# A change to a kernel

A Trainium2 kernel in Tile for eight cores. Each change is traced through the code before it is run; then its result is given, and at the end why.

## The inputs

From the reference program:

~~~python
kernel_name = 'mk_seq_postln_d1_jaxref_r4_a4bc7a'
~~~

The reference program's inputs, by name, type and shape, before any split over the cores:

~~~text
L0_attn_x: bfloat16 [8, 2048, 256]
L0_attn_W_in: bfloat16 [256, 1024]
L0_attn_conv_w: bfloat16 [512, 1, 4]
L0_attn_conv_b: bfloat16 [512]
L0_attn_W_xproj: bfloat16 [512, 33]
L0_attn_A_log: bfloat16 [512, 16]
L0_attn_D: bfloat16 [512]
L0_attn_W_out: bfloat16 [512, 256]
L0_ffn_w_gate: bfloat16 [704, 256]
L0_ffn_w_up: bfloat16 [704, 256]
L0_ffn_w_down: bfloat16 [256, 704]
~~~

## The kernel

This version passes the check below.

~~~python
import concourse.bass as bass
import concourse.tile as tile
from concourse import mybir
from concourse.masks import make_identity
ACTF = mybir.ActivationFunctionType
ALU = mybir.AluOpType
AX = mybir.AxisListType
BF = mybir.dt.bfloat16
F32 = mybir.dt.float32
F16 = mybir.dt.float16
U16 = mybir.dt.uint16
NT = 16
DI = 512
I = 704
PE_CONV = (2, 3)
FPAY = 352 + 192
def input_shard_spec():
    c = ("core_a", "core_b", "hbm")
    return {
        "L0_attn_x": (c, None, None),
        "L0_ffn_w_gate": (c, None),
        "L0_ffn_w_up": (c, None),
        "L0_ffn_w_down": (c, None),
    }
def kernel(tc, ins, outs):
    nc = tc.nc
    out = outs[0]
    x = ins["L0_attn_x"]
    groups = [list(range(8))]
    with (
        tc.sbuf_pool(name="const", bufs=1) as cp,
        tc.sbuf_pool(name="work", bufs=2) as wp,
        tc.psum_pool(name="psA", bufs=4) as psA,
        tc.psum_pool(name="psG", bufs=2) as psG,
    ):
        x_sb = cp.tile([128, NT, 256], BF, name="x_sb")
        xv = x[0].rearrange("(n p) d -> p n d", p=128)
        for q in range(4):
            eng = nc.sync if q % 2 == 0 else nc.scalar
            eng.dma_start(out=x_sb[:, q * 4:(q + 1) * 4, :], in_=xv[:, q * 4:(q + 1) * 4, :])
        win = cp.tile([128, 2, 1024], BF, name="win")
        nc.scalar.dma_start(out=win[:], in_=ins["L0_attn_W_in"].rearrange("(k p) n -> p k n", p=128))
        cw = cp.tile([128, 4, 4], BF, name="cw")
        nc.gpsimd.dma_start(out=cw[:], in_=ins["L0_attn_conv_w"].rearrange("(a p) o j -> p a (o j)", p=128))
        cbD = cp.tile([128, 2, 4], BF, name="cbD")
        nc.gpsimd.dma_start(out=cbD[:, 0, :], in_=ins["L0_attn_conv_b"].rearrange("(a p) -> p a", p=128))
        nc.gpsimd.dma_start(out=cbD[:, 1, :], in_=ins["L0_attn_D"].rearrange("(a p) -> p a", p=128))
        wgu = cp.tile([88, 2, 256], BF, name="wgu")
        nc.sync.dma_start(out=wgu[:, 0, :], in_=ins["L0_ffn_w_gate"][:, :])
        nc.sync.dma_start(out=wgu[:, 1, :], in_=ins["L0_ffn_w_up"][:, :])
        wdn = cp.tile([32, 704], BF, name="wdn")
        nc.sync.dma_start(out=wdn[:], in_=ins["L0_ffn_w_down"][:, :])
        wx = cp.tile([128, 4, 33], BF, name="wx")
        nc.gpsimd.dma_start(out=wx[:], in_=ins["L0_attn_W_xproj"].rearrange("(a p) n -> p a n", p=128))
        wout = cp.tile([128, 4, 256], BF, name="wout")
        nc.sync.dma_start(out=wout[:], in_=ins["L0_attn_W_out"].rearrange("(a p) n -> p a n", p=128))
        ident = cp.tile([128, 128], BF, name="ident")
        make_identity(nc, ident[:])
        mhalf = cp.tile([128, 4], F32, name="mhalf")
        nc.gpsimd.memset(mhalf[:], -0.5)
        cwf = cp.tile([128, 4, 4], F32, name="cwf")
        nc.vector.tensor_copy(cwf[:], cw[:])
        cbDf = cp.tile([128, 2, 4], F32, name="cbDf")
        nc.vector.tensor_copy(cbDf[:], cbD[:])
        warm = psG.tile([128, 1024], F32, name="warm", tag="g")
        for _ in range(24):
            nc.tensor.matmul(warm[:, :128], lhsT=ident[:], rhs=ident[:], start=True, stop=True)
        dgc = cp.tile([128, 4, 4, 128], BF, name="dgc")
        dgD = cp.tile([128, 4, 128], BF, name="dgD")
        for a in range(4):
            for j in range(4 if a in PE_CONV else 0):
                nc.gpsimd.tensor_scalar(dgc[:, a, j, :], ident[:], cwf[:, a, j:j + 1], None, op0=ALU.mult)
            nc.gpsimd.tensor_scalar(dgD[:, a, :], ident[:], cbDf[:, 1, a:a + 1], None, op0=ALU.mult)
        xT = cp.tile([128, 2, 2048], BF, name="xT")
        for c in range(4):
            p = psA.tile([128, 2, 512], BF, name="pxT", tag="a")
            for k in range(2):
                for u in range(4):
                    nc.tensor.transpose(p[:, k, u * 128:(u + 1) * 128],
                                        x_sb[:, c * 4 + u, k * 128:(k + 1) * 128], ident[:])
            nc.vector.tensor_copy(xT[:, :, c * 512:(c + 1) * 512], p[:])
        def quant_rows(src, P, nb, dst, tag):
            am = wp.tile([P, nb], F32, name="am" + tag)
            nc.vector.tensor_reduce(am[:], src, axis=AX.X, op=ALU.max, apply_absolute_value=True)
            sc = wp.tile([P, nb], F32, name="sc" + tag)
            nc.vector.tensor_scalar(sc[:], am[:], 1.0 / 6.0, 1e-12, op0=ALU.mult, op1=ALU.max)
            rs = wp.tile([P, nb], F32, name="rs" + tag)
            nc.vector.tensor_scalar(rs[:], sc[:], 16384.0, None, op0=ALU.mult)
            s2 = wp.tile([P, nb], F32, name="s2" + tag)
            nc.vector.tensor_copy(s2[:], rs[:])
            nc.vector.reciprocal(rs[:], rs[:])
            q = wp.tile([P, nb, 16], F16, name="q" + tag)
            nc.vector.tensor_tensor(q[:], src, rs[:].unsqueeze(2).broadcast_to([P, nb, 16]), op=ALU.mult)
            qu = q[:].bitcast(U16)
            nc.vector.tensor_scalar(qu, qu, 255.0, None, op0=ALU.add)
            nc.vector.tensor_scalar(qu, qu, 0xFE00, None, op0=ALU.bitwise_and)
            nc.vector.tensor_tensor(dst, q[:], s2[:].unsqueeze(2).broadcast_to([P, nb, 16]), op=ALU.mult)
        wguq = cp.tile([88, 2, 16, 16], BF, name="wguq")
        for w in range(2):
            quant_rows(wgu[:, w, :].rearrange("p (b j) -> p b j", j=16), 88, 16,
                       wguq[:, w].rearrange("p j b -> p b j"), "g")
        wdnq = cp.tile([32, 16, 44], BF, name="wdnq")
        quant_rows(wdn[:].rearrange("p (b j) -> p b j", j=16), 32, 44,
                   wdnq[:].rearrange("p j b -> p b j"), "d")
        mine = cp.tile([128, FPAY], BF, name="mine")
        nc.vector.memset(mine[:], 0.0)
        pt = psA.tile([128, 1024], BF, name="pt", tag="a")
        wguf = wguq[:].rearrange("p w j b -> p w (j b)")
        wdnf = wdnq[:].rearrange("p j b -> p (j b)")
        for w in range(2):
            for k in range(2):
                o = (w * 2 + k) * 88
                nc.tensor.transpose(pt[:, o:o + 88], wguf[:, w, k * 128:(k + 1) * 128], ident[:88, :88])
        for kk in range(6):
            n = 128 if kk < 5 else 64
            o = 352 + kk * 32
            nc.tensor.transpose(pt[:n, o:o + 32], wdnf[:, kk * 128:kk * 128 + n], ident[:32, :32])
        nc.vector.tensor_copy(mine[:, :352 + 160], pt[:, :352 + 160])
        nc.vector.tensor_copy(mine[:64, 352 + 160:], pt[:64, 352 + 160:FPAY])
        wall = cp.tile([128, 8, FPAY], BF, name="wall")
        with tc.collective(replica_groups=groups, shared_outs=[wall[:]], sems=1, stream="w") as cc:
            (recv,) = cc.sems
            inc = cc.remote_dma_broadcast_einops(wall[:], mine[:], remote_sem=recv, repeat="R p f -> S p R f")
            cc.wait_inc(recv, inc, acquire=[wall[:]])
        xp = cp.tile([128, 4, 2056], BF, name="xp", tag="R0")
        xc = cp.tile([128, 4, 2048], BF, name="xc")
        sz = cp.tile([128, 4, 2048], BF, name="sz")
        xct = cp.tile([128, NT, 512], BF, name="xct", tag="R1")
        ssm = cp.tile([128, NT, 33], F32, name="ssm")
        nc.gpsimd.memset(xp[:, :, 0:3], 0.0)
        def inproj(col0, h):
            p = psG.tile([128, 1024], F32, name="pin", tag="g")
            for s in range(2):
                for k in range(2):
                    t0 = h * 1024 + s * 512
                    nc.tensor.matmul(p[:, s * 512:(s + 1) * 512], lhsT=win[:, k, col0:col0 + 128],
                                     rhs=xT[:, k, t0:t0 + 512], start=(k == 0), stop=(k == 1))
            return p
        def xproj(a, h):
            p = inproj(a * 128, h)
            nc.scalar.copy(xp[:, a, 3 + h * 1024:3 + (h + 1) * 1024], p[:])
        def conv_pe(a, h):
            p2 = psG.tile([128, 1024], F32, name="pcv", tag="g")
            for s in range(2):
                t0 = h * 1024 + s * 512
                for j in range(4):
                    nc.tensor.matmul(p2[:, s * 512:(s + 1) * 512], lhsT=dgc[:, a, j, :],
                                     rhs=xp[:, a, t0 + j:t0 + j + 512], start=(j == 0), stop=(j == 3))
            nc.scalar.activation(xc[:, a, h * 1024:(h + 1) * 1024], p2[:], ACTF.Silu, bias=cbDf[:, 0, a:a + 1])
        def conv_dve(a, h):
            t0 = h * 1024
            acc = wp.tile([128, 1024], BF, name="cacc")
            nc.vector.tensor_scalar(acc[:], xp[:, a, t0:t0 + 1024], cwf[:, a, 0:1], None, op0=ALU.mult)
            for j in range(1, 4):
                pr = wp.tile([128, 1024], BF, name="cpr")
                nc.vector.tensor_scalar(pr[:], xp[:, a, t0 + j:t0 + j + 1024], cwf[:, a, j:j + 1], None, op0=ALU.mult)
                nc.vector.tensor_tensor(acc[:], acc[:], pr[:], op=ALU.add)
            nc.scalar.activation(xc[:, a, t0:t0 + 1024], acc[:], ACTF.Silu, bias=cbDf[:, 0, a:a + 1])
        def ssm_half(h):
            pss = psA.tile([128, 8, 33], F32, name="pss", tag="a")
            for u in range(8):
                t = h * 8 + u
                for a in range(4):
                    nc.tensor.matmul(pss[:, u, :], lhsT=xc[:, a, t * 128:(t + 1) * 128], rhs=wx[:, a, :],
                                     start=(a == 0), stop=(a == 3))
            nc.vector.tensor_copy(ssm[:, h * 8:(h + 1) * 8, :], pss[:])
        def trans_half(h):
            for u2 in range(4):
                p = psA.tile([128, 2, 512], BF, name="pxc", tag="a")
                for v in range(2):
                    t = h * 8 + u2 * 2 + v
                    for a in range(4):
                        nc.tensor.transpose(p[:, v, a * 128:(a + 1) * 128], xc[:, a, t * 128:(t + 1) * 128], ident[:])
                t = h * 8 + u2 * 2
                nc.vector.tensor_copy(xct[:, t:t + 2, :], p[:])
        def zproj(a, h):
            p = inproj(512 + a * 128, h)
            nc.scalar.activation(sz[:, a, h * 1024:(h + 1) * 1024], p[:], ACTF.Silu)
        for h in range(2):
            for a in range(4):
                xproj(a, h)
                if a in PE_CONV:
                    conv_pe(a, h)
                else:
                    conv_dve(a, h)
            if h == 1:
                for a in range(4):
                    zproj(a, 0)
            ssm_half(h)
            trans_half(h)
        delta = cp.tile([128, NT], F32, name="delta")
        nc.scalar.activation(delta[:], ssm[:, :, 0], ACTF.Softplus)
        dB = cp.tile([128, NT, 16], BF, name="dB")
        nc.vector.scalar_tensor_tensor(dB[:], ssm[:, :, 1:17], 1.0 / 2048.0,
                                       delta[:].unsqueeze(2).broadcast_to([128, NT, 16]),
                                       op0=ALU.mult, op1=ALU.mult)
        Cb = cp.tile([128, NT, 16], BF, name="Cb")
        nc.gpsimd.tensor_copy(Cb[:], ssm[:, :, 17:33])
        CT = cp.tile([16, 2048], BF, name="CT")
        for c in range(2):
            p = psA.tile([16, 1024], BF, name="pCT", tag="a")
            for u in range(8):
                nc.tensor.transpose(p[:, u * 128:(u + 1) * 128], Cb[:, c * 8 + u, :], ident[:])
            nc.vector.tensor_copy(CT[:, c * 1024:(c + 1) * 1024], p[:])
        ph = psA.tile([16, 512], F32, name="ph", tag="a")
        for t in range(NT):
            nc.tensor.matmul(ph[:], lhsT=dB[:, t, :], rhs=xct[:, t, :], start=(t == 0), stop=(t == NT - 1))
        hT = cp.tile([16, 512], BF, name="hT")
        nc.vector.tensor_copy(hT[:], ph[:])
        for a in range(4):
            zproj(a, 1)
        def quant(src, nb, dst, tag):
            am = wp.tile([128, 2, nb], F32, name="qam" + tag)
            nc.vector.tensor_reduce(am[:], src.rearrange("p u j b -> p u b j"), axis=AX.X, op=ALU.max,
                                    apply_absolute_value=True)
            sb = wp.tile([128, 2, nb], BF, name="qsb" + tag)
            nc.vector.tensor_scalar(sb[:], am[:], 16384.0 / 6.0, 16384e-12, op0=ALU.mult, op1=ALU.max)
            rb = wp.tile([128, 2, nb], BF, name="qrb" + tag)
            with nc.allow_low_precision(reason="bf16 block scale"):
                nc.vector.reciprocal(rb[:], sb[:])
            q = wp.tile([128, 2, 16, nb], F16, name="qq" + tag)
            nc.vector.tensor_tensor(q[:], src, rb[:].unsqueeze(2).broadcast_to([128, 2, 16, nb]), op=ALU.mult)
            qu = q[:].bitcast(U16)
            nc.vector.tensor_scalar(qu, qu, 255.0, None, op0=ALU.add)
            nc.vector.tensor_scalar(qu, qu, 0xFE00, None, op0=ALU.bitwise_and)
            eng = nc.gpsimd if tag == "h" else nc.vector
            eng.tensor_tensor(dst, q[:], sb[:].unsqueeze(2).broadcast_to([128, 2, 16, nb]), op=ALU.mult)
        def rstd_of(mv, tag):
            ve = wp.tile([128, 2], F32, name="ve" + tag)
            nc.vector.tensor_scalar(ve[:], mv[:, :, 1], 1e-5, None, op0=ALU.add)
            rstd = wp.tile([128, 2], F32, name="rstd" + tag)
            nc.gpsimd.tensor_tensor(rstd[:], ve[:], mhalf[:, :2], op=ALU.pow)
            nmr = wp.tile([128, 2], F32, name="nmr" + tag)
            nc.vector.scalar_tensor_tensor(nmr[:], mv[:, :, 0], -1.0, rstd[:], op0=ALU.mult, op1=ALU.mult)
            return rstd, nmr
        x1s, x1qTs, hqs, obs = {}, {}, {}, {}
        def stage_a(pr):
            t0 = pr * 256
            g = wp.tile([128, 4, 256], BF, name="g")
            for a2 in range(2):
                p = psA.tile([128, 2, 256], F32, name="py", tag="a")
                for v in range(2):
                    a = a2 * 2 + v
                    nc.tensor.matmul(p[:, v, :], lhsT=hT[:, a * 128:(a + 1) * 128], rhs=CT[:, t0:t0 + 256],
                                     start=True, stop=False)
                    nc.tensor.matmul(p[:, v, :], lhsT=dgD[:, a, :], rhs=xc[:, a, t0:t0 + 256],
                                     start=False, stop=True)
                nc.vector.tensor_tensor(g[:, a2 * 2:a2 * 2 + 2, :], p[:], sz[:, a2 * 2:a2 * 2 + 2, t0:t0 + 256], op=ALU.mult)
            p = psA.tile([128, 2, 256], F32, name="pat", tag="a")
            mv = wp.tile([128, 2, 2], F32, name="mv1")
            for v in range(2):
                for a in range(4):
                    nc.tensor.matmul(p[:, v, :], lhsT=g[:, a, v * 128:(v + 1) * 128], rhs=wout[:, a, :],
                                     start=(a == 0), stop=False)
                for k in range(2):
                    nc.tensor.matmul(p[:, v, k * 128:(k + 1) * 128], lhsT=xT[:, k, t0 + v * 128:t0 + (v + 1) * 128],
                                     rhs=ident[:], start=False, stop=(k == 1))
                st = wp.tile([128, 6], F32, name="st1")
                nc.vector.bn_stats(st[:], p[:, v, :])
                nc.vector.bn_aggr(mv[:, v, :], st[:])
            rstd, nmr = rstd_of(mv, "1")
            x1 = wp.tile([128, 2, 16, 16], BF, name="x1", bufs=4)
            for v in range(2):
                nc.scalar.activation(x1[:, v].rearrange("p j b -> p b j"),
                                     p[:, v].rearrange("p (b j) -> p b j", j=16),
                                     ACTF.Identity, scale=rstd[:, v:v + 1], bias=nmr[:, v:v + 1])
            x1s[pr] = x1
            x1q = wp.tile([128, 2, 16, 16], BF, name="x1q")
            quant(x1[:], 16, x1q[:], "x")
            x1qT = wp.tile([128, 2, 256], BF, name="x1qT", bufs=3)
            x1qTs[pr] = x1qT
            p = psA.tile([128, 2, 256], BF, name="pxq", tag="a")
            x1qf = x1q[:].rearrange("p u j b -> p u (j b)")
            for k in range(2):
                for v in range(2):
                    nc.tensor.transpose(p[:, k, v * 128:(v + 1) * 128], x1qf[:, v, k * 128:(k + 1) * 128], ident[:])
            nc.scalar.copy(x1qT[:], p[:])
        def stage_b(pr):
            x1qT = x1qTs.pop(pr)
            hh = wp.tile([128, 2, 16, 44], BF, name="hh")
            for v in range(2):
                pg = psG.tile([128, 2, 512], F32, name="pg", tag="g")
                pu = psG.tile([128, 2, 512], F32, name="pu", tag="g")
                for w, pp in ((0, pg), (1, pu)):
                    for hf in range(2):
                        for k in range(2):
                            o = w * 176 + k * 88
                            nc.tensor.matmul(pp[:, hf, :352], lhsT=x1qT[:, k, v * 128:(v + 1) * 128],
                                             rhs=wall[:, hf * 4:hf * 4 + 4, o:o + 88],
                                             start=(k == 0), stop=(k == 1))
                sg = wp.tile([128, 2, 352], BF, name="sg")
                nc.scalar.activation(sg[:], pg[:, :, :352], ACTF.Silu)
                nc.vector.tensor_tensor(
                    hh[:, v].rearrange("p j (f b) -> p f b j", f=2),
                    pu[:, :, :352].rearrange("p f (b j) -> p f b j", j=16),
                    sg[:].rearrange("p f (b j) -> p f b j", j=16), op=ALU.mult)
            hq = wp.tile([128, 2, 16, 44], BF, name="hq")
            hqs[pr] = hq
            quant(hh[:], 44, hq[:], "h")
        def stage_c(pr):
            x1 = x1s.pop(pr)
            hqf = hqs.pop(pr)[:].rearrange("p u j b -> p u (j b)")
            if pr % 2 == 0:
                obs[pr // 2] = wp.tile([128, 4, 256], BF, name="ob")
            ob = obs[pr // 2]
            mv = wp.tile([128, 2, 2], F32, name="mv2")
            r2 = wp.tile([128, 2, 256], F32, name="r2")
            for v in range(2):
                p = psA.tile([128, 6, 128], BF, name="phq", tag="a")
                for kk in range(6):
                    n = 128 if kk < 5 else 64
                    nc.tensor.transpose(p[:n, kk, :], hqf[:, v, kk * 128:kk * 128 + n], ident[:])
                hqT = wp.tile([128, 6, 128], BF, name="hqT")
                nc.scalar.copy(hqT[:, :5, :], p[:, :5, :])
                nc.scalar.copy(hqT[:64, 5, :], p[:64, 5, :])
                pd = psA.tile([128, 256], F32, name="pd", tag="a")
                for kk in range(6):
                    n = 128 if kk < 5 else 64
                    nc.tensor.matmul(pd[:], lhsT=hqT[:n, kk, :],
                                     rhs=wall[:n, :, 352 + kk * 32:352 + kk * 32 + 32],
                                     start=(kk == 0), stop=(kk == 5))
                nc.vector.tensor_tensor(r2[:, v].rearrange("p (b j) -> p b j", j=16),
                                        pd[:].rearrange("p (b j) -> p b j", j=16),
                                        x1[:, v].rearrange("p j b -> p b j"), op=ALU.add)
                st = wp.tile([128, 6], F32, name="st2")
                nc.vector.bn_stats(st[:], r2[:, v, :])
                nc.vector.bn_aggr(mv[:, v, :], st[:])
            rstd, nmr = rstd_of(mv, "2")
            for v in range(2):
                nc.gpsimd.tensor_scalar(ob[:, (pr % 2) * 2 + v, :], r2[:, v, :], rstd[:, v:v + 1], nmr[:, v:v + 1],
                                        op0=ALU.mult, op1=ALU.add)
            if pr % 2 == 0:
                return
            c = pr // 2
            every = cp.tile([128, 8, 1024], BF, name=f"every{c}", tag=f"R{c % 2}")
            with tc.collective(replica_groups=groups, shared_outs=[every[:]], sems=1, stream="o") as cc:
                (recv,) = cc.sems
                inc = cc.remote_dma_broadcast_einops(every[:], ob[:].rearrange("p u f -> p (u f)"), remote_sem=recv,
                                                     repeat="R p f -> S p R f")
                cc.wait_inc(recv, inc, acquire=[every[:]])
            for r in range(8):
                nc.sync.dma_start(out=out[r, c * 512:(c + 1) * 512, :].rearrange("(u p) f -> p u f", p=128),
                                  in_=every[:, r, :].rearrange("p (u f) -> p u f", f=256))
        NP = NT // 2
        for s in range(NP + 3):
            if s < NP:
                stage_a(s)
            if 0 <= s - 1 < NP:
                stage_b(s - 1)
            if 0 <= s - 3 < NP:
                stage_c(s - 3)
~~~

## The check

Each version is built for the chip and then run in the instruction-level simulator with its race detector on. The run must end, and the outputs must be finite and agree with the reference within bounds. A version can fail by a data race, a semaphore race, a deadlock, NaN or inf, wrong values, a read of memory that it has not written, or a refusal by the build. The simulator fills memory that was never written with NaN and refuses most reads of bytes that still belong to an earlier tile. Tile gives a tile its slot at its first write; tiles of one tag take their slots in the order in which the code first writes them, while other ready work may be reordered; a deadlock over slots is found when the kernel is built.

## Change 1, to the kernel above

~~~diff
--- before.py
+++ after.py
@@ -13,7 +13,8 @@
 DI = 512
 I = 704
 PE_CONV = (2, 3)
-FPAY = 352 + 192
+RND = 1.5 * 2.0 ** 32
+FPAY = 352 + 352
 def input_shard_spec():
     c = ("core_a", "core_b", "hbm")
     return {
@@ -99,29 +100,37 @@
         for w in range(2):
             quant_rows(wgu[:, w, :].rearrange("p (b j) -> p b j", j=16), 88, 16,
                        wguq[:, w].rearrange("p j b -> p b j"), "g")
-        wdnq = cp.tile([32, 16, 44], BF, name="wdnq")
+        wdnq = cp.tile([32, 768], BF, name="wdnq")
         quant_rows(wdn[:].rearrange("p (b j) -> p b j", j=16), 32, 44,
-                   wdnq[:].rearrange("p j b -> p b j"), "d")
+                   wdnq[:, :704].rearrange("p (j b) -> p b j", j=16), "d")
+        nc.vector.tensor_copy(wdnq[:, 704:], wdnq[:, :64])
         mine = cp.tile([128, FPAY], BF, name="mine")
-        nc.vector.memset(mine[:], 0.0)
         pt = psA.tile([128, 1024], BF, name="pt", tag="a")
         wguf = wguq[:].rearrange("p w j b -> p w (j b)")
-        wdnf = wdnq[:].rearrange("p j b -> p (j b)")
         for w in range(2):
             for k in range(2):
                 o = (w * 2 + k) * 88
                 nc.tensor.transpose(pt[:, o:o + 88], wguf[:, w, k * 128:(k + 1) * 128], ident[:88, :88])
-        for kk in range(6):
-            n = 128 if kk < 5 else 64
-            o = 352 + kk * 32
-            nc.tensor.transpose(pt[:n, o:o + 32], wdnf[:, kk * 128:kk * 128 + n], ident[:32, :32])
-        nc.vector.tensor_copy(mine[:, :352 + 160], pt[:, :352 + 160])
-        nc.vector.tensor_copy(mine[:64, 352 + 160:], pt[:64, 352 + 160:FPAY])
+        for kk in range(11):
+            o, c0 = 352 + kk * 32, (kk * 128 if kk < 6 else 64 + (kk - 6) * 128)
+            nc.tensor.transpose(pt[:, o:o + 32], wdnq[:, c0:c0 + 128], ident[:32, :32])
+        nc.vector.tensor_copy(mine[:], pt[:, :FPAY])
         wall = cp.tile([128, 8, FPAY], BF, name="wall")
         with tc.collective(replica_groups=groups, shared_outs=[wall[:]], sems=1, stream="w") as cc:
             (recv,) = cc.sems
             inc = cc.remote_dma_broadcast_einops(wall[:], mine[:], remote_sem=recv, repeat="R p f -> S p R f")
             cc.wait_inc(recv, inc, acquire=[wall[:]])
+        wgp = cp.tile([128, 4, 16, 44], BF, name="wgp")
+        wgs = wall[:, :, :352].rearrange("p (q e) (m c) -> p q e m c", e=2, c=88)
+        wgd = wgp[:].rearrange("p m j (q b) -> p m q j b", q=4)
+        def regather():
+            for q in range(4):
+                ev, od = wgs[:, q, 0], wgs[:, q, 1]
+                d = wgd[:, :, q]
+                nc.gpsimd.tensor_copy(d[:, :, :, 0:5], ev[:, :, 0:80].rearrange("p m (b j) -> p m j b", j=16))
+                nc.gpsimd.tensor_copy(d[:, :, 0:8, 5], ev[:, :, 80:88])
+                nc.gpsimd.tensor_copy(d[:, :, 8:16, 5], od[:, :, 0:8])
+                nc.gpsimd.tensor_copy(d[:, :, :, 6:11], od[:, :, 8:88].rearrange("p m (b j) -> p m j b", j=16))
         xp = cp.tile([128, 4, 2056], BF, name="xp", tag="R0")
         xc = cp.tile([128, 4, 2048], BF, name="xc")
         sz = cp.tile([128, 4, 2048], BF, name="sz")
@@ -209,34 +218,51 @@
         nc.vector.tensor_copy(hT[:], ph[:])
         for a in range(4):
             zproj(a, 1)
-        def quant(src, nb, dst, tag):
+        regather()
+        S = {}
+        def scales(src, nb, tag, st):
             am = wp.tile([128, 2, nb], F32, name="qam" + tag)
             nc.vector.tensor_reduce(am[:], src.rearrange("p u j b -> p u b j"), axis=AX.X, op=ALU.max,
                                     apply_absolute_value=True)
-            sb = wp.tile([128, 2, nb], BF, name="qsb" + tag)
+            sb = wp.tile([128, 2, nb], BF, name="qsb" + tag, bufs=3)
             nc.vector.tensor_scalar(sb[:], am[:], 16384.0 / 6.0, 16384e-12, op0=ALU.mult, op1=ALU.max)
+            st["sb" + tag] = sb
+        def fp4(src, nb, tag, st):
+            sb = st["sb" + tag]
             rb = wp.tile([128, 2, nb], BF, name="qrb" + tag)
             with nc.allow_low_precision(reason="bf16 block scale"):
                 nc.vector.reciprocal(rb[:], sb[:])
-            q = wp.tile([128, 2, 16, nb], F16, name="qq" + tag)
+            q = wp.tile([128, 2, 16, nb], F16, name="qq" + tag, bufs=3)
             nc.vector.tensor_tensor(q[:], src, rb[:].unsqueeze(2).broadcast_to([128, 2, 16, nb]), op=ALU.mult)
             qu = q[:].bitcast(U16)
-            nc.vector.tensor_scalar(qu, qu, 255.0, None, op0=ALU.add)
-            nc.vector.tensor_scalar(qu, qu, 0xFE00, None, op0=ALU.bitwise_and)
-            eng = nc.gpsimd if tag == "h" else nc.vector
-            eng.tensor_tensor(dst, q[:], sb[:].unsqueeze(2).broadcast_to([128, 2, 16, nb]), op=ALU.mult)
-        def rstd_of(mv, tag):
+            nc.vector.tensor_scalar(qu, qu, RND, RND, op0=ALU.add, op1=ALU.subtract)
+            st["q" + tag] = q
+        def rescale(nb, tag, dst, st):
+            sb, q = st.pop("sb" + tag), st.pop("q" + tag)
+            nc.gpsimd.tensor_tensor(dst, q[:], sb[:].unsqueeze(2).broadcast_to([128, 2, 16, nb]), op=ALU.mult)
+        def stats(p, tag, st):
+            mv = wp.tile([128, 2, 2], F32, name="mv" + tag)
+            for v in range(2):
+                b6 = wp.tile([128, 6], F32, name="st" + tag)
+                nc.vector.bn_stats(b6[:], p[:, v, :])
+                nc.vector.bn_aggr(mv[:, v, :], b6[:])
             ve = wp.tile([128, 2], F32, name="ve" + tag)
             nc.vector.tensor_scalar(ve[:], mv[:, :, 1], 1e-5, None, op0=ALU.add)
             rstd = wp.tile([128, 2], F32, name="rstd" + tag)
             nc.gpsimd.tensor_tensor(rstd[:], ve[:], mhalf[:, :2], op=ALU.pow)
+            st["mv" + tag], st["rstd" + tag] = mv, rstd
+        def normalise(p, tag, dst, st):
+            mv, rstd = st.pop("mv" + tag), st.pop("rstd" + tag)
             nmr = wp.tile([128, 2], F32, name="nmr" + tag)
             nc.vector.scalar_tensor_tensor(nmr[:], mv[:, :, 0], -1.0, rstd[:], op0=ALU.mult, op1=ALU.mult)
-            return rstd, nmr
-        x1s, x1qTs, hqs, obs = {}, {}, {}, {}
-        def stage_a(pr):
+            for v in range(2):
+                o, i = dst(v), p[:, v]
+                if len(o.shape) == 3:
+                    i = i.rearrange("p (b j) -> p b j", j=16)
+                nc.scalar.activation(o, i, ACTF.Identity, scale=rstd[:, v:v + 1], bias=nmr[:, v:v + 1])
+        def y_mm(st, pr):
             t0 = pr * 256
-            g = wp.tile([128, 4, 256], BF, name="g")
+            st["py"] = []
             for a2 in range(2):
                 p = psA.tile([128, 2, 256], F32, name="py", tag="a")
                 for v in range(2):
@@ -245,90 +271,83 @@
                                      start=True, stop=False)
                     nc.tensor.matmul(p[:, v, :], lhsT=dgD[:, a, :], rhs=xc[:, a, t0:t0 + 256],
                                      start=False, stop=True)
+                st["py"].append(p)
+        def y_gate(st, pr):
+            t0 = pr * 256
+            g = wp.tile([128, 4, 256], BF, name="g")
+            for a2, p in enumerate(st.pop("py")):
                 nc.vector.tensor_tensor(g[:, a2 * 2:a2 * 2 + 2, :], p[:], sz[:, a2 * 2:a2 * 2 + 2, t0:t0 + 256], op=ALU.mult)
+            st["g"] = g
+        def attn_mm(st, pr):
+            g = st.pop("g")
             p = psA.tile([128, 2, 256], F32, name="pat", tag="a")
-            mv = wp.tile([128, 2, 2], F32, name="mv1")
             for v in range(2):
+                nc.tensor.matmul(p[:, v, :], lhsT=ident[:], rhs=x_sb[:, pr * 2 + v, :], start=True, stop=False)
                 for a in range(4):
                     nc.tensor.matmul(p[:, v, :], lhsT=g[:, a, v * 128:(v + 1) * 128], rhs=wout[:, a, :],
-                                     start=(a == 0), stop=False)
-                for k in range(2):
-                    nc.tensor.matmul(p[:, v, k * 128:(k + 1) * 128], lhsT=xT[:, k, t0 + v * 128:t0 + (v + 1) * 128],
-                                     rhs=ident[:], start=False, stop=(k == 1))
-                st = wp.tile([128, 6], F32, name="st1")
-                nc.vector.bn_stats(st[:], p[:, v, :])
-                nc.vector.bn_aggr(mv[:, v, :], st[:])
-            rstd, nmr = rstd_of(mv, "1")
-            x1 = wp.tile([128, 2, 16, 16], BF, name="x1", bufs=4)
-            for v in range(2):
-                nc.scalar.activation(x1[:, v].rearrange("p j b -> p b j"),
-                                     p[:, v].rearrange("p (b j) -> p b j", j=16),
-                                     ACTF.Identity, scale=rstd[:, v:v + 1], bias=nmr[:, v:v + 1])
-            x1s[pr] = x1
-            x1q = wp.tile([128, 2, 16, 16], BF, name="x1q")
-            quant(x1[:], 16, x1q[:], "x")
-            x1qT = wp.tile([128, 2, 256], BF, name="x1qT", bufs=3)
-            x1qTs[pr] = x1qT
+                                     start=False, stop=(a == 3))
+            st["pat"] = p
+        def x1q_T(st):
             p = psA.tile([128, 2, 256], BF, name="pxq", tag="a")
-            x1qf = x1q[:].rearrange("p u j b -> p u (j b)")
+            x1qf = st.pop("x1q")[:].rearrange("p u j b -> p u (j b)")
             for k in range(2):
                 for v in range(2):
                     nc.tensor.transpose(p[:, k, v * 128:(v + 1) * 128], x1qf[:, v, k * 128:(k + 1) * 128], ident[:])
+            x1qT = wp.tile([128, 2, 256], BF, name="x1qT", bufs=3)
             nc.scalar.copy(x1qT[:], p[:])
-        def stage_b(pr):
-            x1qT = x1qTs.pop(pr)
-            hh = wp.tile([128, 2, 16, 44], BF, name="hh")
+            st["x1qT"] = x1qT
+        def gu(st, v):
+            x1qT = st["x1qT"]
+            if v == 0:
+                st["sg"] = wp.tile([128, 2, 704], BF, name="sg")
+                st["up"] = wp.tile([128, 2, 704], BF, name="up")
+            for w, key in ((0, "sg"), (1, "up")):
+                pp = psG.tile([128, 2, 512], F32, name="pg", tag="g")
+                for hf in range(2):
+                    for k in range(2):
+                        nc.tensor.matmul(pp[:, hf, :352], lhsT=x1qT[:, k, v * 128:(v + 1) * 128],
+                                         rhs=wgp[:, w * 2 + k, hf * 8:hf * 8 + 8, :],
+                                         start=(k == 0), stop=(k == 1))
+                dst = st[key][:, v].rearrange("p (f n) -> p f n", f=2)
+                if w == 0:
+                    nc.scalar.activation(dst, pp[:, :, :352], ACTF.Silu)
+                else:
+                    nc.scalar.copy(dst, pp[:, :, :352])
+        def hmul(st):
+            hh = wp.tile([128, 2, 16, 44], BF, name="hh", bufs=3)
+            nc.vector.tensor_tensor(hh[:].rearrange("p u j b -> p u (j b)"), st.pop("up")[:], st.pop("sg")[:], op=ALU.mult)
+            st["hh"] = hh
+        def hq_T(st):
+            hqf = st.pop("hq")[:].rearrange("p u j b -> p (u j b)")
+            hqT = wp.tile([128, 11, 128], BF, name="hqT")
+            p = psA.tile([128, 6, 128], BF, name="phq", tag="a")
+            nc.tensor.transpose(p[:, 0, :], hqf[:, 640:768], ident[:])
+            for kk in range(5):
+                nc.tensor.transpose(p[:, 1 + kk, :], hqf[:, kk * 128:(kk + 1) * 128], ident[:])
+            nc.scalar.copy(hqT[:, :6, :], p[:])
+            p = psA.tile([128, 5, 128], BF, name="phr", tag="a")
+            for kk in range(5):
+                nc.tensor.transpose(p[:, kk, :], hqf[:, 768 + kk * 128:896 + kk * 128], ident[:])
+            nc.scalar.copy(hqT[:, 6:, :], p[:])
+            st["hqT"] = hqT
+        def down_mm(st):
+            hqT, x1 = st.pop("hqT"), st.pop("x1")
+            p = psA.tile([128, 2, 256], F32, name="pd", tag="a")
             for v in range(2):
-                pg = psG.tile([128, 2, 512], F32, name="pg", tag="g")
-                pu = psG.tile([128, 2, 512], F32, name="pu", tag="g")
-                for w, pp in ((0, pg), (1, pu)):
-                    for hf in range(2):
-                        for k in range(2):
-                            o = w * 176 + k * 88
-                            nc.tensor.matmul(pp[:, hf, :352], lhsT=x1qT[:, k, v * 128:(v + 1) * 128],
-                                             rhs=wall[:, hf * 4:hf * 4 + 4, o:o + 88],
-                                             start=(k == 0), stop=(k == 1))
-                sg = wp.tile([128, 2, 352], BF, name="sg")
-                nc.scalar.activation(sg[:], pg[:, :, :352], ACTF.Silu)
-                nc.vector.tensor_tensor(
-                    hh[:, v].rearrange("p j (f b) -> p f b j", f=2),
-                    pu[:, :, :352].rearrange("p f (b j) -> p f b j", j=16),
-                    sg[:].rearrange("p f (b j) -> p f b j", j=16), op=ALU.mult)
-            hq = wp.tile([128, 2, 16, 44], BF, name="hq")
-            hqs[pr] = hq
-            quant(hh[:], 44, hq[:], "h")
-        def stage_c(pr):
-            x1 = x1s.pop(pr)
-            hqf = hqs.pop(pr)[:].rearrange("p u j b -> p u (j b)")
+                nc.tensor.matmul(p[:, v, :], lhsT=ident[:], rhs=x1[:, v].rearrange("p j b -> p b j"),
+                                 start=True, stop=False)
+                for kk in range(5):
+                    nc.tensor.matmul(p[:, v, :], lhsT=hqT[:, 1 + v * 5 + kk, :],
+                                     rhs=wall[:, :, 352 + (v * 6 + kk) * 32:384 + (v * 6 + kk) * 32], start=False, stop=False)
+                nc.tensor.matmul(p[:, v, :], lhsT=hqT[v * 64:(v + 1) * 64, 0, :],
+                                 rhs=wall[v * 64:(v + 1) * 64, :, 352 + 160:352 + 192], start=False, stop=True)
+            st["pd"] = p
+        obs = {}
+        def out_norm(st, pr):
             if pr % 2 == 0:
                 obs[pr // 2] = wp.tile([128, 4, 256], BF, name="ob")
             ob = obs[pr // 2]
-            mv = wp.tile([128, 2, 2], F32, name="mv2")
-            r2 = wp.tile([128, 2, 256], F32, name="r2")
-            for v in range(2):
-                p = psA.tile([128, 6, 128], BF, name="phq", tag="a")
-                for kk in range(6):
-                    n = 128 if kk < 5 else 64
-                    nc.tensor.transpose(p[:n, kk, :], hqf[:, v, kk * 128:kk * 128 + n], ident[:])
-                hqT = wp.tile([128, 6, 128], BF, name="hqT")
-                nc.scalar.copy(hqT[:, :5, :], p[:, :5, :])
-                nc.scalar.copy(hqT[:64, 5, :], p[:64, 5, :])
-                pd = psA.tile([128, 256], F32, name="pd", tag="a")
-                for kk in range(6):
-                    n = 128 if kk < 5 else 64
-                    nc.tensor.matmul(pd[:], lhsT=hqT[:n, kk, :],
-                                     rhs=wall[:n, :, 352 + kk * 32:352 + kk * 32 + 32],
-                                     start=(kk == 0), stop=(kk == 5))
-                nc.vector.tensor_tensor(r2[:, v].rearrange("p (b j) -> p b j", j=16),
-                                        pd[:].rearrange("p (b j) -> p b j", j=16),
-                                        x1[:, v].rearrange("p j b -> p b j"), op=ALU.add)
-                st = wp.tile([128, 6], F32, name="st2")
-                nc.vector.bn_stats(st[:], r2[:, v, :])
-                nc.vector.bn_aggr(mv[:, v, :], st[:])
-            rstd, nmr = rstd_of(mv, "2")
-            for v in range(2):
-                nc.gpsimd.tensor_scalar(ob[:, (pr % 2) * 2 + v, :], r2[:, v, :], rstd[:, v:v + 1], nmr[:, v:v + 1],
-                                        op0=ALU.mult, op1=ALU.add)
+            normalise(st.pop("pd"), "2", lambda v: ob[:, (pr % 2) * 2 + v, :], st)
             if pr % 2 == 0:
                 return
             c = pr // 2
@@ -343,9 +362,49 @@
                                   in_=every[:, r, :].rearrange("p (u f) -> p u f", f=256))
         NP = NT // 2
         for s in range(NP + 3):
-            if s < NP:
-                stage_a(s)
-            if 0 <= s - 1 < NP:
-                stage_b(s - 1)
-            if 0 <= s - 3 < NP:
-                stage_c(s - 3)
+            A = s if s < NP else None
+            B = s - 1 if 0 <= s - 1 < NP else None
+            Q = s - 2 if 0 <= s - 2 < NP else None
+            C = s - 3 if 0 <= s - 3 < NP else None
+            if A is not None:
+                S[A] = {}
+                y_mm(S[A], A)
+            if C is not None:
+                hq_T(S[C])
+            if Q is not None:
+                scales(S[Q]["hh"][:], 44, "h", S[Q])
+            if B is not None:
+                gu(S[B], 0)
+            if A is not None:
+                y_gate(S[A], A)
+            if C is not None:
+                down_mm(S[C])
+            if A is not None:
+                attn_mm(S[A], A)
+            if Q is not None:
+                fp4(S[Q]["hh"][:], 44, "h", S[Q])
+            if A is not None:
+                stats(S[A]["pat"], "1", S[A])
+            if C is not None:
+                stats(S[C]["pd"], "2", S[C])
+            if A is not None:
+                x1 = wp.tile([128, 2, 16, 16], BF, name="x1", bufs=5)
+                S[A]["x1"] = x1
+                normalise(S[A].pop("pat"), "1", lambda v: x1[:, v].rearrange("p j b -> p b j"), S[A])
+            if B is not None:
+                gu(S[B], 1)
+            if Q is not None:
+                hq = wp.tile([128, 2, 16, 44], BF, name="hq")
+                rescale(44, "h", hq[:], S[Q])
+                S[Q]["hq"] = hq
+            if C is not None:
+                out_norm(S[C], C)
+            if B is not None:
+                hmul(S[B])
+            if A is not None:
+                scales(x1[:], 16, "x", S[A])
+                fp4(x1[:], 16, "x", S[A])
+                x1q = wp.tile([128, 2, 16, 16], BF, name="x1q")
+                rescale(16, "x", x1q[:], S[A])
+                S[A]["x1q"] = x1q
+                x1q_T(S[A])
~~~

### Trace

1. The hunks, in order.
   - `RND = 1.5 * 2.0 ** 32` is added, and `FPAY` grows from 544 to 704.
   - `wdnq` becomes `[32, 768]`; the memset of `mine` goes; `pt` takes eleven down transposes.
   - `wgp` and `regather()` are new: 16 GpSimd copies out of `wall`.
   - `quant` is split into `scales`, `fp4` and `rescale`, with a new rounding; `rstd_of` is split into `stats` and `normalise`.
   - Stages a, b and c become short functions. The residuals go through PE; `hqT` packs both token tiles into 11 chunks; new tile names here are `up` and `phr`.
   - The main loop interleaves A, B, Q and C at s, s-1, s-2 and s-3.

2. Is all of `mine` written now that the memset is gone? The gate and up transposes write `pt[:, 0:352]` on 128 partitions. For kk = 0, 5, 6 and 10, `c0` is 0, 640, 64 and 576, each taking 128 columns. The end columns are 768 for kk=5 and 704 for kk=10, inside 768. Output columns run to 352 + 352 = 704, or 1408 bytes, inside one 2 KiB bank. `tensor_copy(mine[:], pt[:, :FPAY])` reads only written cells.

3. Columns 704..767 of `wdnq` come from `tensor_copy(wdnq[:, 704:], wdnq[:, :64])`. It reads what `quant_rows` wrote through `wdnq[:, :704].rearrange("p (j b) -> p b j", j=16)`, shape [32, 44, 16], matching its source. This is a read after write on VectorE, where issue order does not give visibility; the tiles are tracked, so Tile puts in the wait. Chunk 5 holds features 640..703 on partitions 0..63 and 0..63 on partitions 64..127.

4. `regather` indices. Rank r holds hidden features 88r..88r+87. For q=0: even rank c 0..79 are blocks 0..4, c 80..87 are block 5 with j 0..7; odd rank c 0..7 are block 5 with j 8..15, c 8..87 are blocks 6..10. The four copies write exactly `0:5`, `[0:8, 5]`, `[8:16, 5]` and `6:11`. At q=3 the blocks are 33..43, so all 44 are covered. Shapes agree: [128, 4, 16, 5] on both sides, then [128, 4, 8]. All operands are SBUF, legal for GpSimd. The read of `wall` follows `cc.wait_inc(recv, inc, acquire=[wall[:]])`.

5. `gu` reads `wgp[:, w * 2 + k, hf * 8:hf * 8 + 8, :]`, 8*44 = 352 columns, into `pp[:, hf, :352]`, one bank per hf. Column order becomes (j b), so `sg`, `up` and `hh` flattened to `(j b)` agree elementwise. Block m = w*2+k matches the offset `(w * 2 + k) * 88`.

6. Does the new rounding give the old grid? At 1.5*2^32 one fp32 ulp is 2^(32-23) = 512. Adding RND to an integer 0..65535 rounds to a multiple of 512, nearest even; subtracting is exact. The Trainium skill says VectorE computes in fp32 with integers converted, so op0 rounds before op1. RND is exact in fp32. Sign bit 32768 is 64*512, so it survives. The old code took remainder 256 down; the new takes it to even. FP4 code parity equals the multiple's parity, so this is ties-to-even, and only exact ties move. The largest magnitude, 6, cannot reach the midpoint 7 by bf16 scale error. Values stay within small quantisation differences.

7. `hq_T`: `hqf` is [128, 1408]. Slice 640:768 gives u0 features 640..703 on partitions 0..63 and u1 features 0..63 on 64..127. Slots 1..5 are u0 0..639; slots 6..10 start at 768 and end at 896+512 = 1408, u1 features 64..703.

8. `down_mm`: v=0 pairs slot 1+kk with wall chunk kk; v=1 pairs slot 6+kk with chunk 6+kk, whose features begin at 64+128kk. The tails use chunk 5 at 352+160, partitions 0..63 for v=0 and 64..127 for v=1, agreeing with step 3. Both operands start at partition 64 for v=1, an allowed row position.

9. Do those two K=64 row tiles collide in the one bank of `pd`? The Trainium skill warns that different row tiles may not write one bank at once. Between the v=0 tail (rows 0..63) and the v=1 tail (rows 64..127) stand six full-K matmuls: the ident one and kk 0..4. They use all rows, and matmuls start and complete in program order, so the tails cannot overlap.

10. Accumulation flags: in `pd` and `pat` the v=0 group finishes before v=1's `start=True` clears the bank's bits. The clear leaves data intact. The residual `rhs=x_sb[:, pr * 2 + v, :]` is token tile 2pr+v in natural columns; `x1` rearranged to `p b j` is natural order too, matching `wall`'s r*32 output columns.

11. Slots of tag "a" (4), middle trip: py0, py1, phq, phr fill four. `y_gate` and the two scalar copies release them before `pd`, `pat` and `pxq` are first written. At the next trip `pd` and `pat` have been read by `normalise`, `pxq` by `scalar.copy`. psG: pg is read before its slot returns. Program order itself satisfies every slot request, so there is no cycle. At s=0 only A runs; at s=8 A is None and `x1` is unused; at s=10 only C=7 runs.

12. SBUF lifetimes: `x1` is made at s and read at s+3 before that trip's new one, so 3 are live plus one, under bufs=5. `hh` spans s+1 to s+2 with 3; `hq` s+2 to s+3 with 2; `x1qT` s to s+1 with 3. `sb` and `q` are popped in the same trip.

13. Space: the const pool sums to about 125.6 KB and work to about 77.9 KB, near 203,500 bytes against about 212,800 usable. The margin is about 9 KB.

14. Engines: `normalise` on ScalarE reads PSUM and writes SBUF bf16; `rescale` on GpSimd takes SBUF only; `ob` is now written by ScalarE before the unchanged collective, which still reads the tracked tile. `every` takes R0 and R1 as before.

15. No fault was met. The riskiest new access is the split chunk, `hqT[v * 64:(v + 1) * 64, 0, :]` against `wall` partitions 64..127, closed by `nc.vector.tensor_copy(wdnq[:, 704:], wdnq[:, :64])` and the intervening full-K matmuls. The forecast is a pass, with residual doubt on tie rounding and on the builder's view of the half-array matmul.

Verdict before the run: it passes the check (chance of passing: 82 in 100).

### Result

The version failed with a data race.

~~~text
concourse.bass_interp.WorkerRaceCondition: Worker process crashed during simulation: 1 (exit code 1), 2 (exit code 1), 3 (exit code 1), 4 (exit code 1), 5 (exit code 1), 6 (exit code 1), 7 (exit code 1), 8 (exit code 1)
Worker 1 raised bass_rust.PsumBankConflict: PSUM bank conflict (core 0): PE WRITE(pd_976) and the earlier PE WRITE(pd_976) both use PSUM bank 2, partitions 0-31, and nothing orders them: the earlier instruction is PE instruction #918 and engine PE is only synchronized with PE instructions through #888. PSUM collision: two Tensor Engine matmuls from different row tiles (stationary operands at SBUF partitions 0 and 64, tiling mode 64x128) write the same PSUM bank quadrant (partitions 0-127 and 0-127) without ordering. The PE array runs different row tiles of one tiling mode concurrently; on trn2 [cut]
Prior Instruction I-983 :  PE Matmult out=[dt.float32@pd_976_set:[[512, 128], [1, 256]]] in=[dt.bfloat16@wall_281_set+512:[[5632, 64], [704, 8], [1, 32]], dt.bfloat16@hqT_939_set:[[1408, 64], [1, 128]]] start_tensor_calc=False stop_tensor_calc=True tile_size=(64, 128) tile_position=(0, 0) ldweights=False  layer=timed_kernel
Current Instruction I-990 :  PE Matmult out=[dt.float32@pd_976_set+256:[[512, 128], [1, 256]]] in=[dt.bfloat16@wall_281_set+360960:[[5632, 64], [704, 8], [1, 32]], dt.bfloat16@hqT_939_set+90112:[[1408, 64], [1, 128]]] start_tensor_calc=False stop_tensor_calc=True tile_size=(64, 128) tile_position=(64, 0) ldweights=False  update:S[PE_88]+=14 layer=timed_kernel
Prior Instruction Traceback:
File "kernel.py", line 381, in kernel
down_mm(S[C])
File "kernel.py", line 342, in down_mm
nc.tensor.matmul(p[:, v, :], lhsT=hqT[v * 64:(v + 1) * 64, 0, :],
~~~

## Trying a fix

Both PE writes named are tails in `down_mm`. I-983 is v=0: `hqT` and `wall` partitions 0..63, tile_position (0, 0). I-990 is v=1: partitions 64..127 (`wall` offset 360960 = 64*5632 + 512), position (64, 0). Both write the one bank of `pd`, at columns 0 and 256. The ident matmul and kk 0..4 lie between, but step 9 wrongly took them for ordering: #918 is the earlier write, and PE is synchronized only through #888. The slices `v * 64:(v + 1) * 64`, added by the change, set it off. The message is cut after trn2. A repair can use separate banks, a wait or an explicit drain, or no row tiles. Two banks would disturb the slots; a weight tile `wtl`, zero in the other half, lets both tails use all 128 rows. No other matmul starts above partition 0.

~~~diff
--- before.py
+++ after.py
@@ -124,5 +124,10 @@
         wgs = wall[:, :, :352].rearrange("p (q e) (m c) -> p q e m c", e=2, c=88)
         wgd = wgp[:].rearrange("p m j (q b) -> p m q j b", q=4)
+        wtl = cp.tile([128, 2, 8, 32], BF, name="wtl")
+        nc.vector.memset(wtl[:], 0.0)
         def regather():
+            for v in range(2):
+                nc.vector.tensor_copy(wtl[v * 64:(v + 1) * 64, v, :, :],
+                                      wall[v * 64:(v + 1) * 64, :, 352 + 160:352 + 192])
             for q in range(4):
                 ev, od = wgs[:, q, 0], wgs[:, q, 1]
@@ -340,6 +345,5 @@
                     nc.tensor.matmul(p[:, v, :], lhsT=hqT[:, 1 + v * 5 + kk, :],
                                      rhs=wall[:, :, 352 + (v * 6 + kk) * 32:384 + (v * 6 + kk) * 32], start=False, stop=False)
-                nc.tensor.matmul(p[:, v, :], lhsT=hqT[v * 64:(v + 1) * 64, 0, :],
-                                 rhs=wall[v * 64:(v + 1) * 64, :, 352 + 160:352 + 192], start=False, stop=True)
+                nc.tensor.matmul(p[:, v, :], lhsT=hqT[:, 0, :], rhs=wtl[:, v, :, :], start=False, stop=True)
             st["pd"] = p
         obs = {}
~~~

Both tails become full-K matmuls, so no row tile at partition 64 remains. The other token tile's 64 features meet zeros and add nothing, provided `hqT` is finite. `wtl` costs 2*8*32*2 = 1024 bytes per partition against about 9 KB of margin and adds no PSUM slot. Its copies wait for `wall` through `acquire`. What remains is a fault that the first one hid, chiefly the new rounding or a later slot or collective order. Chance of passing: 86 in 100.

The patched version passed the check.

The run confirms that the patched version passes the whole check, the new rounding and the slot order included; it was not run on a chip. The patch cures the fault: `down_mm` has no row tile above partition 0. It keeps the packed chunk 5 and gives up 1024 bytes per partition, one memset and two copies. "Two banks would disturb the slots" is too strong: two `pd` tiles, `pat` and `pxq` fit tag "a"'s four (counted, not run).

## Why change 1 failed

The rule is in the message and in the Trainium skill's PSUM page: different row tiles may not access one bank at once, and software must order them. Before the change, both tails were `hqT[:n, kk, :]` from partition 0, and each token tile had its own `pd`.

For the chip it is unclear: the skill measured collisions between such writes, but also states that matmuls start and complete in program order; with six full-array matmuls between, an overlap is not shown (not run).

The trace in hindsight. Step 9 asked the right question about the right pair and closed it wrongly. It took in-order start and completion for an ordering between row tiles, though Tile leaves two TensorE writes to one bank to queue order, which does not suffice across row tiles. Step 8's "an allowed row position" is right about legality and says nothing of the bank. Step 15 named this access as riskiest, then rested on the same argument; its other closer, the `wdnq` copy, only supplies data.

Steps 6 and 11, the rounding and the slots, raised no fault in the run of the patched version. Step 13's totals are not itemised; the patched version, 1024 bytes larger, still got past allocation.

To carry over. When a change slices a matmul's contraction rows so that two matmuls of one tiling mode start at different partitions (here 0 and 64), check that their outputs lie in different PSUM banks or bank quadrants or that a wait or an explicit drain orders them; queue order, even with full-height matmuls between, does not satisfy the checker.
